# A change to a kernel

A Trainium2 kernel in raw Bass. Each change is traced through the code before it is run; then its result is given, and at the end why.

## The inputs

From the reference program:

~~~python
kernel_name = 'mk_early_fusion_d2_tok_img768_r4_3024fa'
~~~

The reference program's inputs, by name, type and shape:

~~~text
x: float32 [16, 3, 128, 128]
txt: float32 [16, 32, 192]
L0_tok_ln_weight: float32 [3840]
L0_tok_ln_bias: float32 [3840]
L0_tok_proj_weight: float32 [192, 3840]
L0_tok_proj_bias: float32 [192]
L0_attn_W_reduce: float32 [192, 96]
L0_attn_b_reduce: float32 [96]
L0_attn_W_qkv: float32 [96, 288]
L0_attn_b_qkv: float32 [288]
L0_attn_W_proj: float32 [96, 192]
L0_attn_b_proj: float32 [192]
L0_ffn_w_router: float32 [192, 8]
L0_ffn_wi: float32 [8, 192, 768]
L0_ffn_wo: float32 [8, 768, 192]
L1_attn_w_qkv: float32 [576, 192]
L1_attn_w_proj: float32 [192, 192]
L1_attn_b_proj: float32 [192]
L1_ffn_slot_params: float32 [192, 8, 4]
L1_ffn_scale: float32 []
L1_ffn_W_down: float32 [8, 192, 24]
L1_ffn_b_down: float32 [8, 24]
L1_ffn_W_up: float32 [8, 24, 192]
L1_ffn_b_up: float32 [8, 192]
~~~

## The kernel

This version passes the check below. Parts that the changes do not touch are left out, as marked.

~~~python
from contextlib import ExitStack
import concourse.bass as bass
from concourse import mybir
ALU = mybir.AluOpType
ACT = mybir.ActivationFunctionType
F32 = mybir.dt.float32
AX_X = mybir.AxisListType.X
B, C, IMG, PATCH = 16, 3, 128, 16
SIDE = IMG // PATCH
IMG_TOK = SIDE * SIDE
TXT_TOK = 32
N = IMG_TOK + TXT_TOK
D = 192
HD = D // 2
PAIRS = B // 2
PATCH_DIM = PATCH * PATCH * 5 * C
K_IN = C * PATCH * PATCH
K_HALO = C * 4 * PATCH
KT_IN = K_IN // 128
KT = KT_IN + 2
HALO2 = K_HALO - 128
W_TILES = 5 * KT_IN + 1
C1, HEADS0, HDIM0, SEGS = 96, 12, 8, 4
SEG = N // SEGS
GRP = 4
NGRP = HEADS0 // GRP
PADSEG = 32
SCALE0 = float(HDIM0) ** -0.5
E, F = 8, 768
S = 2 * N
CAP = int(2 * 1.25 * S / E)
PADCAP = 64
FT = F // 128
SLOTS = PAIRS * CAP
NS, PS_, HS = 8, 4, 24
NP = NS * PS_
LN_EPS = 1e-5
L1_EPS = 1e-12
L2_EPS = 1e-6
TINY = 1e-18
CONSTS = [("ident", 128), ("ones", 128), ("tri", 96), ("l1mask", 96), ("iota", CAP), ("vmask", 32),
# ... lines 42 to 46 left out
CONST_W = _at
def build(nc, xin, xhalo, txt, wtok, wtok2, lnw, lnb, tokbias, consts, wred, bred, wqkv0, bqkv0, wproj0, bproj0,
          wrouter, wi, wo, wq1, wkv1, wproj1, bproj1, slots, lscale, wdown, bdown, wup, bup, out):
    with ExitStack() as ctx:
        def sb(name, shape, dt=F32):
            return ctx.enter_context(nc.sbuf_tensor("sb_" + name, shape, dt))
        sems = {}
        def sem(name):
            if name not in sems:
                sems[name] = ctx.enter_context(nc.semaphore(name))
            return sems[name]
        PS = ctx.enter_context(nc.psum_tensor("banks", [128, 8, 512], F32))
        cst = sb("cst", [128, CONST_W])
        def const(name, rows=128):
            a, w = CONST_AT[name]
            return cst[0:rows, a:a + w]
        h = sb("h", [N, B, D])
        shared = sb("w_tok_e_out", [128, PAIRS * E // 2, D])
        w_tok = shared[:, 0:W_TILES]
        w_tok2 = sb("w_tok2", [HALO2, D])
        ln_w = sb("ln_w", [128, W_TILES + 1])
        ln_b = sb("ln_b", [128, W_TILES + 1])
        shared2 = sb("tok_xeT", [128, 2 * E * PAIRS * CAP])
# ... lines 70 to 85 left out
        stat6 = sb("stat6", [N, 4, 6])
        mv = sb("mv", [N, 4, 2])
        rs_tmp = sb("rs_tmp", [128, 8, 4])
        rs = sb("rs", [128, 4])
        xn = sb("xn", [N, 4, D])
        xnT = sb("xnT", [HD, 2, 2, 2 * N])
        xrT = sb("xrT", [C1, 2, 2 * N])
        xr_rep = sb("xr_rep", [C1, 2, 2 * SEGS, GRP, SEG])
        qT = sb("qT", [C1, 2, 2, SEGS, PADSEG])
# ... lines 95 to 98 left out
        shared4 = sb("hidT_attn", [128, 2 * FT * SLOTS])
        v_exp = shared4[0:GRP * SEG, 0:1536].rearrange("k (q p s c) -> k q p s c", q=2, p=2, s=SEGS)
        prob = shared4[:, 1536:1536 + 1152].rearrange("t (q g p k) -> t q g p k", q=2, g=NGRP, p=2)
        probT = shared4[0:GRP * SEG, 2688:2688 + 1536].rearrange("k (q p g t) -> k q p g t", q=2, p=2, g=NGRP)
        w_router = sb("w_router", [HD, 2, E])
        xn2 = sb("xn2", [N, B, D])
        logits = sb("logits", [N, B, E])
        r_top = sb("r_top", [N, 6, B])
        r_e = sb("r_e", [N, 6, B, E])
        slot_of = sb("slot_of", [N, B, E])
# ... lines 109 to 135 left out
        b_down = sb("b_down", [HD, 2])
        w_up = sb("w_up", [HD, 2, D])
        b_up = sb("b_up", [128, D])
        xs = sb("xs", [N, 4, D])
        xsT = sb("xsT", [HD, 2, 4 * N])
        cmb = sb("cmb", [N, 4, NP])
        c_st = sb("c_st", [N, 3, 4])
        cmbT = sb("cmbT", [128, 4, N])
        dspT = sb("dspT", [128, N])
        d_st = sb("d_st", [128, 3])
        dsp = sb("dsp", [N, 4 * NP])
        x_tT = shared3[:, 0:2 * B * NP].rearrange("k (a s) -> k a s", a=2)
        hidS = sb("hidS", [HD, 2, B * NP])
        y_t = shared2[:, 0:4 * D].rearrange("s (j d) -> s j d", j=4)
        ident = const("ident")
        ones = const("ones")
        def stand(eng):
            eng.sem_inc(sem("carried_" + ("ve" if eng is nc.vector else "pe")), 1)
        def flip(dst, src):
            rows = src.shape[0]
            return nc.tensor.transpose(dst, src, ident[0:rows, 0:rows])
        block = ctx.enter_context(nc.Block())
        @block.sync
        def _(sp):
            sp.dma_start(cst[:], consts).then_inc(sem("cst_in"), 16)
            sp.dma_start(ln_w[:], lnw).then_inc(sem("lnwb_in"), 16)
            sp.dma_start(ln_b[:], lnb).then_inc(sem("lnwb_in"), 16)
            sp.dma_start(tok_bias[:], tokbias.partition_broadcast(128)).then_inc(sem("tokbias_in"), 16)
            for c in range(3):
                a, b = c * 10, (c + 1) * 10 + (c == 2)
                sp.dma_start(w_tok[:, a:b], wtok[:, a:b]).then_inc(sem(f"wtok_in{c}"), 16)
            sp.dma_start(w_tok2[:], wtok2).then_inc(sem("wtok2_in"), 16)
            sp.dma_start(h[IMG_TOK:N], txt.rearrange("b t d -> t b d")).then_inc(sem("txt_in"), 16)
            for q in range(2):
                sp.dma_start(x_k[:, q, 0:KT - 1], xin[q]).then_inc(sem(f"x_in{q}"), 16)
                sp.dma_start(x_k[0:HALO2, q, KT - 1], xhalo[q]).then_inc(sem(f"x_in{q}"), 16)
            with sp.Fori(1, PAIRS // 2) as i:
                for q in range(2):
                    sp.wait_ge(sem("tok_ps"), i * 2 + (q - 1))
                    sp.dma_start(x_k[:, q, 0:KT - 1], xin[bass.ds(i * 2 + q, 1)]).then_inc(sem(f"x_in{q}"), 16)
                    sp.dma_start(x_k[0:HALO2, q, KT - 1], xhalo[bass.ds(i * 2 + q, 1)]).then_inc(sem(f"x_in{q}"), 16)
            n = 0
            for dst, src in [(w_red[:], wred), (b_red[:], bred), (w_qkv0[:], wqkv0), (b_qkv0[:], bqkv0),
                             (w_proj0[:], wproj0), (b_proj0[:], bproj0.partition_broadcast(N)),
                             (w_router[:], wrouter)]:
                sp.dma_start(dst, src).then_inc(sem("attn0_in"), 16)
            for dst, src in [(w_q1[:], wq1), (w_kv1[:], wkv1), (w_proj1[:], wproj1),
                             (b_proj1[:], bproj1.partition_broadcast(N)), (slot_raw[:], slots),
                             (l_scale[:], lscale.partition_broadcast(HD)), (w_down[:], wdown), (b_down[:], bdown),
                             (w_up[:], wup), (b_up[:], bup)]:
                sp.dma_start(dst, src).then_inc(sem("layer1_in"), 16)
            with sp.Fori(0, E // 2) as i:
                for q in range(2):
                    sp.wait_ge(sem("eo_ps"), i * 4 + 2 * q + 2)
                    sp.dma_start(wi_sl[:, q], wi[bass.ds(i * 2 + q, 1)]).then_inc(sem(f"wexp_in{q}"), 16)
                    sp.dma_start(wo_sl[:, q], wo[bass.ds(i * 2 + q, 1)]).then_inc(sem(f"wexp_in{q}"), 16)
            out_v = out.rearrange("b t d -> t b d")
            for b in range(0, B, 4):
                sp.wait_ge(sem("y_added"), b + 4)
                sp.dma_start(out_v[:, b:b + 4], h[:, b:b + 4]).then_inc(sem("stored"), 16)
            sp.wait_ge(sem("stored"), 16 * (B // 4))
        @block.gpsimd
        def _(gp):
            gp.memset(qT[:], 0.0).then_inc(sem("pads_zero"), 1)
            gp.wait_ge(sem("w_eff"), KT)
            gp.wait_ge(sem("bias_row_ps"), 1)
            gp.memset(shared[:], 0.0).then_inc(sem("pads_zero"), 1)
            gp.wait_ge(sem("cst_in"), 16)
            gp.tensor_copy(w_eff[:, :, D], const("mult")).then_inc(sem("mult_ready"), 1)
            gp.wait_ge(sem("attn0_in"), 16 * 7)
            with gp.Fori(0, B // 4) as i:
                gp.wait_ge(sem("a_xn"), i * 4 + 4)
                for p in range(4):
                    hp = h[:, bass.ds(i * 4 + p, 1), :]
                    gp.tensor_tensor(hp, hp, b_proj0[:].unsqueeze(1), ALU.add).then_inc(sem("h_biased"), 1)
                gp.wait_ge(sem("r_xn"), i * 4 + 4)
                gp.tensor_copy(xn2[:, bass.ds(i * 4, 4), :], xn[:]).then_inc(sem("r_kept"), 1)
            with gp.Fori(0, PAIRS // 2) as i:
                for q in range(2):
                    gp.wait_ge(sem("disp_ps"), i * 4 + 2 * q + 2)
                    if q == 0:
                        gp.wait_ge(sem("r_kept"), B // 4)
                    gp.tensor_copy(x_disp[:, q], xn2[:, bass.ds(i * 4 + 2 * q, 2), :]).then_inc(sem("xdisp"), 1)
            gp.wait_ge(sem("layer1_in"), 16 * 10)
            gp.wait_ge(sem("xeT"), 2 * PAIRS + 4)
            gp.memset(shared3[:], 0.0).then_inc(sem("pads_zero"), 1)
            with gp.Fori(0, B // 4) as i:
                gp.wait_ge(sem("b_xn"), i * 4 + 4)
                for p in range(4):
                    hp = h[:, bass.ds(i * 4 + p, 1), :]
                    gp.tensor_tensor(hp, hp, b_proj1[:].unsqueeze(1), ALU.add).then_inc(sem("h_biased"), 1)
        @block.tensor
        def _(pe):
# ... lines 229 to 257 left out
                                              start=(t == 0), stop=(t == KT - 1))
                    mm.then_inc(sem("tok_ps"), 1)
            pe.wait_ge(sem("attn0_in"), 16 * 7)
            pe.wait_ge(sem("pads_zero"), 2)
            with pe.Fori(0, B // 4) as i:
                for q in range(2):
                    pe.wait_ge(sem("a_xn"), i * 4 + 2 * q + 2)
                    for p in range(2):
                        for kh in range(2):
                            mm = flip(PS[0:HD, 4 * q, (kh * 2 + p) * N:(kh * 2 + p + 1) * N],
                                      xn[:, 2 * q + p, kh * HD:(kh + 1) * HD])
                    mm.then_inc(sem("a_xnT_ps"), 1)
                for q in range(2):
                    pe.wait_ge(sem("a_xnT"), i * 2 + q + 1)
# ... lines 272 to 289 left out
                for q in range(2):
# ... lines 291 to 293 left out
                    for g in range(NGRP):
                        if g == 2:
                            pe.wait_ge(sem("a_vexp"), i * 4 + 2 * q + 1)
                            stand(pe)
                        rows = slice(g * 32, g * 32 + 32)
# ... lines 299 to 302 left out
                                    qT[rows, q, p, s], k_exp[rows, q, :, p * N + s * SEG:p * N + (s + 1) * SEG],
                                    start=True, stop=True)
                    mm.then_inc(sem("a_s_ps"), 1)
                for q in range(2):
                    pe.wait_ge(sem("a_prob"), i * 2 + q + 1)
                    pe.wait_ge(sem("a_vexp"), i * 4 + 2 * q + 2)
                    for p in range(2):
                        for g in range(NGRP):
                            mm = flip(PS[0:GRP * SEG, 4 * q + (0 if p else 3), g * 128:(g + 1) * 128], prob[:, q, g, p])
# ... lines 312 to 325 left out
                        mm = nc.tensor.matmul(PS[0:N, 4 * q + 2, p * D:(p + 1) * D], oT[:, q, p * N:(p + 1) * N], w_proj0[:],
                                              start=True, stop=True)
                    mm.then_inc(sem("a_proj_ps"), 1)
                for q in range(2):
                    pe.wait_ge(sem("r_xn"), i * 4 + 2 * q + 2)
                    for p in range(2):
                        for kh in range(2):
                            mm = flip(PS[0:HD, 4 * q, (kh * 2 + p) * N:(kh * 2 + p + 1) * N],
                                      xn[:, 2 * q + p, kh * HD:(kh + 1) * HD])
                    mm.then_inc(sem("r_xnT_ps"), 1)
                for q in range(2):
                    pe.wait_ge(sem("r_xnT"), i * 2 + q + 1)
                    for p in range(2):
                        for kh in range(2):
                            mm = nc.tensor.matmul(PS[0:N, 4 * q + 1, p * E:(p + 1) * E], xnT[:, q, kh, p * N:(p + 1) * N],
                                                  w_router[:, kh], start=(kh == 0), stop=(kh == 1))
                    mm.then_inc(sem("r_logit_ps"), 1)
            pe.wait_ge(sem("r_choice"), 2)
            tri, one96 = const("tri", N), ones[0:N, 0:N]
            first, second = r_e[:, 2].rearrange("t (g p) e -> t p g e", p=2), r_e[:, 4].rearrange("t (g p) e -> t p g e", p=2)
# ... lines 346 to 354 left out
            with pe.Fori(0, PAIRS // 2) as i:
                for q in range(2):
# ... lines 357 to 359 left out
                    for dh in range(2):
# ... lines 361 to 364 left out
                        mm.then_inc(sem("disp_ps"), 1)
            pe.wait_ge(sem("xeT"), 2 * PAIRS + 4)
            with pe.Fori(0, E // 2) as i:
                for q in range(2):
# ... lines 369 to 456 left out
            with pe.Fori(0, 4) as i:
# ... lines 458 to 473 left out
                pe.wait_ge(sem("s_dspT"), i + 1)
                flip(PS[0:N, 4, 0:128], dspT[:]).then_inc(sem("s_dsp_ps"), 1)
                pe.wait_ge(sem("s_cmb"), i + 1)
                flip(PS[:, 5, 0:N], cmb[:].rearrange("t p n -> t (p n)")).then_inc(sem("s_cmbT_ps"), 1)
                pe.wait_ge(sem("s_dsp"), i + 1)
                for p in range(4):
# ... lines 480 to 507 left out
        def _(act):
            def rsqrt_seed(var, tmp, dst, eps, done):
                nc.scalar.activation(tmp, var, ACT.Ln, bias=eps).then_inc(sem("act_ln"), 1)
                act.wait_ge(sem("act_ln"), done)
                return nc.scalar.activation(dst, tmp, ACT.Exp, scale=-0.5)
# ... lines 513 to 524 left out
                               i * 2 + q + 1).then_inc(sem("tok_seed"), 1)
            LN0 = PAIRS
            act.wait_ge(sem("attn0_in"), 16 * 7)
            act.wait_ge(sem("pads_zero"), 2)
            with act.Fori(0, B // 4) as i:
                act.wait_ge(sem("a_mv"), i * 4 + 4)
                rsqrt_seed(mv[:, :, 1], rs_tmp[0:N, 0], rs_tmp[0:N, 1], eps[0:N],
                           i * 2 + LN0 + 1).then_inc(sem("a_seed"), 1)
                for q in range(2):
                    act.wait_ge(sem("a_xnT_ps"), i * 2 + q + 1)
                    nc.scalar.copy(xnT[:, q].rearrange("k a t -> k (a t)"), PS[0:HD, 4 * q, 0:4 * N]).then_inc(sem("a_xnT"), 1)
                for q in range(2):
                    act.wait_ge(sem("a_xr_ps"), i * 2 + q + 1)
                    nc.scalar.activation(xrT[:, q], PS[0:C1, 4 * q + 1, 0:2 * N], ACT.Identity, bias=b_red[:]
                                         ).then_inc(sem("a_xrT"), 1)
# ... lines 540 to 547 left out
                for q in range(2):
                    act.wait_ge(sem("a_sub"), i * 2 + q + 1)
                    nc.scalar.activation(prob[:, q], prob[:, q], ACT.Exp, scale=SCALE0).then_inc(sem("a_exp"), 1)
                for q in range(2):
                    for p in range(2):
                        act.wait_ge(sem("a_probT_ps"), i * 4 + 2 * q + p + 1)
                        nc.scalar.copy(probT[:, q, p].rearrange("k g t -> k (g t)"),
                                       PS[0:GRP * SEG, 4 * q + (0 if p else 3), 0:NGRP * 128]).then_inc(sem("a_probT"), 1)
                for q in range(2):
                    act.wait_ge(sem("a_oT_ps"), i * 2 + q + 1)
                    nc.scalar.activation(oT[:, q], PS[0:C1, 4 * q + 1, 0:2 * N], ACT.Identity, bias=b_qkv0[:, 2:3]
                                         ).then_inc(sem("a_oT"), 1)
                act.wait_ge(sem("r_mv"), i * 4 + 4)
                rsqrt_seed(mv[:, :, 1], rs_tmp[0:N, 0], rs_tmp[0:N, 1], eps[0:N],
                           i * 2 + LN0 + 2).then_inc(sem("r_seed"), 1)
                for q in range(2):
                    act.wait_ge(sem("r_xnT_ps"), i * 2 + q + 1)
                    nc.scalar.copy(xnT[:, q].rearrange("k a t -> k (a t)"), PS[0:HD, 4 * q, 0:4 * N]).then_inc(sem("r_xnT"), 1)
                for q in range(2):
                    act.wait_ge(sem("r_logit_ps"), i * 2 + q + 1)
                    nc.scalar.copy(logits[:, bass.ds(i * 4 + 2 * q, 2), :],
                                   PS[0:N, 4 * q + 1, 0:2 * E].rearrange("t (p e) -> t p e", p=2)).then_inc(sem("r_logit"), 1)
            LN1 = LN0 + 2 * (B // 4)
            act.wait_ge(sem("r_shift"), 1)
            nc.scalar.activation(r_e[:, 1], r_e[:, 0], ACT.Exp).then_inc(sem("r_exp"), 1)
            with act.Fori(0, PAIRS // 2) as i:
# ... lines 574 to 586 left out
            with act.Fori(0, B // 4) as i:
# ... lines 588 to 592 left out
                act.wait_ge(sem("b_mv"), i * 4 + 4)
                rsqrt_seed(mv[:, :, 1], rs_tmp[0:N, 0], rs_tmp[0:N, 1], eps[0:N], i + LN1 + 1).then_inc(sem("b_seed"), 1)
                for q in range(2):
                    act.wait_ge(sem("b_xnT_ps"), i * 2 + q + 1)
                    nc.scalar.copy(xnT[:, q].rearrange("k a t -> k (a t)"), PS[0:HD, 4 * q + 3, 0:4 * N]
                                   ).then_inc(sem("b_xnT"), 1)
                for q in range(2):
# ... lines 600 to 602 left out
                    act.wait_ge(sem("b_q_ps"), i * 2 + q + 1)
                    nc.scalar.copy(q1T[:, q].rearrange("k a t -> k (a t)"), PS[0:HD, 4 * q + 2, 0:4 * N]).then_inc(sem("b_q1T"), 1)
                for q in range(2):
                    act.wait_ge(sem("b_oT_ps"), i * 2 + q + 1)
# ... lines 607 to 609 left out
            act.wait_ge(sem("slot_ss"), 1)
            rsqrt_seed(slot_s[:, 0], slot_s[:, 1], slot_s[:, 2], 0.0, LN2 + 1).then_inc(sem("slot_seed"), 1)
            LN3 = LN2 + 1
            with act.Fori(0, 4) as i:
                act.wait_ge(sem("s_mv"), i * 4 + 4)
                rsqrt_seed(mv[:, :, 1], rs_tmp[0:N, 0], rs_tmp[0:N, 1], eps[0:N], i * 2 + LN3 + 1).then_inc(sem("s_seed"), 1)
                act.wait_ge(sem("s_varmax"), i + 1)
                rsqrt_seed(rs_tmp[0:N, 5], rs_tmp[0:N, 6], rs_tmp[0:N, 7], 0.0, i * 2 + LN3 + 2).then_inc(sem("s_seed"), 1)
                act.wait_ge(sem("s_xsT_ps"), i + 1)
                for kh in range(2):
                    nc.scalar.copy(xsT[:, kh], PS[0:HD, kh, 0:4 * N]).then_inc(sem("s_xsT"), 1)
                act.wait_ge(sem("s_dmax"), i + 1)
                nc.scalar.activation(dspT[:], PS[:, 3, 0:N], ACT.Exp, bias=d_st[:, 0:1],
# ... lines 623 to 625 left out
                act.wait_ge(sem("s_dsp_ps"), i + 1)
                nc.scalar.copy(dsp[:], PS[0:N, 4, 0:128]).then_inc(sem("s_dsp"), 1)
                act.wait_ge(sem("s_cmbT_ps"), i + 1)
                nc.scalar.copy(cmbT[:, bass.ds(i, 1), :], PS[:, 5:6, 0:N]).then_inc(sem("s_cmbT"), 1)
                act.wait_ge(sem("s_xt_ps"), i + 1)
                nc.scalar.copy(x_tT[:, :, bass.ds(i * 128, 128)], PS[0:HD, 6, 0:256].rearrange("k (a s) -> k a s", a=2)
                               ).then_inc(sem("s_xtT"), 1)
            for mh in range(2):
                act.wait_ge(sem("s_hid_ps"), mh + 1)
                nc.scalar.activation(hidS[:, mh], PS[0:HD, mh], ACT.Gelu, bias=b_down[:, mh:mh + 1]).then_inc(sem("s_gelu"), 1)
        @block.vector
        def _(ve):
            def refine(var, eps, seed, t, dst, base, per, i, k):
                def tick(ins, j):
                    ins.then_inc(sem("dve_newton"), 1)
                    ve.wait_ge(sem("dve_newton"), i * (4 * per) + (base + 4 * k + j))
                tick(ve.scalar_tensor_tensor(t[0], var, eps, seed, ALU.add, ALU.mult), 1)
                tick(ve.tensor_tensor(t[1], t[0], seed, ALU.mult), 2)
                tick(ve.tensor_scalar(t[2], t[1], -0.5, 1.5, ALU.mult, ALU.add), 3)
                tick(ve.tensor_tensor(dst, t[2], seed, ALU.mult), 4)
            ve.sem_inc(sem("e_out"), 4)
            ve.memset(eps_col[:, 0:1], LN_EPS).then_inc(sem("eps_ready"), 1)
            ve.memset(eps_col[:, 1:2], 0.0).then_inc(sem("eps_ready"), 1)
            ve.wait_ge(sem("lnwb_in"), 32)
# ... lines 650 to 696 left out
                                                tok_mid[rows], st[rows, 9:10], bias_row[rows], ALU.mult, ALU.add
                                                ).then_inc(sem("h_tok"), 1)
            NW0 = 4 * PAIRS
            def moments(i, np_, name, base, per):
                stand(ve)
                for p in range(np_):
                    ve.bn_stats(stat6[:, p], h[:, bass.ds(i * np_ + p, 1), :].rearrange("t b d -> t (b d)")
                                ).then_inc(sem("stat6"), 1)
                for p in range(np_):
                    ve.wait_ge(sem("stat6"), i * per + (base + p + 1))
                    stand(ve)
                    ve.bn_aggr(mv[:, p], stat6[:, p]).then_inc(sem(name + "_mv"), 1)
            def normalize(i, np_, name, dst, scale):
                for p in range(np_):
                    ve.tensor_scalar(dst[:, p], h[:, bass.ds(i * np_ + p, 1), :].rearrange("t b d -> t (b d)"),
                                     mv[:, p, 0:1], scale[0:N, p:p + 1], ALU.subtract, ALU.mult).then_inc(sem(name), 1)
            tmp4 = [rs_tmp[0:N, 2], rs_tmp[0:N, 3], rs_tmp[0:N, 4]]
            ve.wait_ge(sem("txt_in"), 16)
            ve.wait_ge(sem("h_tok"), B)
            ve.wait_ge(sem("attn0_in"), 16 * 7)
            hm = const("headmask", C1).unsqueeze(2).to_broadcast([C1, GRP, 2 * N])
            vm = const("vmask", GRP * SEG)
            every_key = [128, NGRP, 2 * GRP, SEG]
            with ve.Fori(0, B // 4) as i:
                moments(i, 4, "a", 0, 8)
                ve.wait_ge(sem("a_seed"), i + 1)
                refine(mv[:, :, 1], LN_EPS, rs_tmp[0:N, 1], tmp4, rs[0:N], NW0, 2, i, 0)
                normalize(i, 4, "a_xn", xn, rs)
                for q in range(2):
                    ve.wait_ge(sem("a_qk_ps"), i * 2 + q + 1)
                    ve.scalar_tensor_tensor(k_exp[:, q], PS[0:C1, 4 * q, 2 * N:4 * N].unsqueeze(1).to_broadcast([C1, GRP, 2 * N]),
                                            b_qkv0[:, 1:2], hm, ALU.add, ALU.mult).then_inc(sem("a_kexp"), 1)
                for q in range(2):
                    for p in range(2):
                        ve.wait_ge(sem("a_v_ps"), i * 4 + 2 * q + p + 1)
                        ve.tensor_tensor(v_exp[:, q, p].rearrange("k s (g c) -> k (s g) c", g=NGRP),
                                         PS[0:GRP * SEG, 4 * q + 2 + p, 0:SEGS * C1].rearrange("k (a c) -> k a c", c=32),
                                         vm.unsqueeze(1).to_broadcast([GRP * SEG, SEGS * NGRP, 32]), ALU.mult
                                         ).then_inc(sem("a_vexp"), 1)
                for q in range(2):
                    s_ps = PS[:, 4 * q:4 * q + NGRP, 0:2 * GRP * SEG].rearrange("q g (h k) -> q g h k", k=SEG)
# ... lines 738 to 740 left out
                    ve.wait_ge(sem("a_max"), i * 2 + q + 1)
                    ve.tensor_tensor(pr, s_ps, smax[:, q].unsqueeze(3).to_broadcast(every_key), ALU.subtract
                                     ).then_inc(sem("a_sub"), 1)
                for q in range(2):
                    pr = prob[:, q].rearrange("q g p (h k) -> q g (p h) k", k=SEG)
                    ve.wait_ge(sem("a_exp"), i * 2 + q + 1)
                    ve.tensor_reduce(ssum[:, q], pr, AX_X, ALU.add).then_inc(sem("a_sum"), 1)
                    ve.wait_ge(sem("a_sum"), i * 4 + 2 * q + 1)
                    ve.reciprocal(ssum[:, q], ssum[:, q]).then_inc(sem("a_sum"), 1)
                    ve.wait_ge(sem("a_sum"), i * 4 + 2 * q + 2)
                    ve.tensor_tensor(pr, pr, ssum[:, q].unsqueeze(3).to_broadcast(every_key), ALU.mult
                                     ).then_inc(sem("a_prob"), 1)
                for q in range(2):
                    ve.wait_ge(sem("a_proj_ps"), i * 2 + q + 1)
                    ve.wait_ge(sem("h_biased"), i * 4 + 4)
                    hp = h[:, bass.ds(i * 4 + 2 * q, 2), :]
                    ve.tensor_tensor(hp, hp, PS[0:N, 4 * q + 2, 0:2 * D].rearrange("t (p d) -> t p d", p=2), ALU.add
                                     ).then_inc(sem("a_h"), 1)
                ve.wait_ge(sem("a_h"), i * 2 + 2)
                moments(i, 4, "r", 4, 8)
                ve.wait_ge(sem("r_seed"), i + 1)
                refine(mv[:, :, 1], LN_EPS, rs_tmp[0:N, 1], tmp4, rs[0:N], NW0, 2, i, 1)
                normalize(i, 4, "r_xn", xn, rs)
                ve.wait_ge(sem("r_kept"), i + 1)
                ve.wait_ge(sem("r_xnT_ps"), i * 2 + 2)
            NW1 = NW0 + 8 * (B // 4)
            def wide(x):
                return x.unsqueeze(2).to_broadcast([N, B, E])
            step = [0]
            def then(ins):
                step[0] += 1
                ins.then_inc(sem("r_step"), 1)
                ve.wait_ge(sem("r_step"), step[0])
            rev = const("rev", N).unsqueeze(1).to_broadcast([N, B, E])
            ve.wait_ge(sem("r_logit"), PAIRS)
            then(ve.tensor_reduce(r_top[:, 0], logits[:], AX_X, ALU.max))
            ve.tensor_tensor(r_e[:, 0], logits[:], wide(r_top[:, 0]), ALU.subtract).then_inc(sem("r_shift"), 1)
            def pick(src, best, tmp, dst):
                then(ve.tensor_tensor(tmp, src, wide(best), ALU.is_equal))
                then(ve.tensor_tensor(tmp, tmp, rev, ALU.mult))
                then(ve.tensor_reduce(r_top[:, 1], tmp, AX_X, ALU.max))
                return ve.tensor_tensor(dst, tmp, wide(r_top[:, 1]), ALU.is_equal)
# ... lines 783 to 799 left out
            iota = const("iota", N).unsqueeze(1).to_broadcast([N, E, CAP])
            def place(b):
                return slot_of[:, bass.ds(b, 1), :].rearrange("t b e -> t (b e)").unsqueeze(2).to_broadcast([N, E, CAP])
            with ve.Fori(0, PAIRS // 2) as i:
                for q in range(2):
                    ve.wait_ge(sem("disp_ps"), i * 4 + 2 * q + 2)
                    for p in range(2):
                        ve.tensor_tensor(onehot[:, q, p].rearrange("t (e c) -> t e c", e=E), iota,
                                         place(i * 4 + (2 * q + p)), ALU.is_equal).then_inc(sem("onehot"), 1)
            ve.wait_ge(sem("pads_zero"), 2)
            with ve.Fori(0, E // 2) as i:
                for q in range(2):
                    for half in range(2):
# ... lines 813 to 817 left out
                            ).then_inc(sem("e_out"), 1)
            ve.wait_ge(sem("layer1_in"), 16 * 10)
            l1m = const("l1mask", HD)
            ve.wait_ge(sem("pads_zero"), 3)
            with ve.Fori(0, B // 4) as i:
                for q in range(2):
                    for p in range(2):
# ... lines 825 to 833 left out
                    ve.tensor_tensor(hp, hp, PS[0:N, 4 * q + 2, 0:2 * D].rearrange("t (p d) -> t p d", p=2), ALU.add
                                     ).then_inc(sem("moe_h"), 1)
                ve.wait_ge(sem("moe_h"), i * 2 + 2)
                moments(i, 4, "b", 4 * B // 2, 4)
                ve.wait_ge(sem("b_seed"), i + 1)
                refine(mv[:, :, 1], LN_EPS, rs_tmp[0:N, 1], tmp4, rs[0:N], NW1, 1, i, 0)
                normalize(i, 4, "b_xn", xn, rs)
# ... lines 841 to 891 left out
            for a in range(2):
                ve.tensor_tensor(slot_n[:, a].rearrange("k (n s) -> k n s", n=NS),
                                 slot_raw[:, a].rearrange("k (n s) -> k n s", n=NS),
                                 slot_s[:, 5, a * PS_:(a + 1) * PS_].unsqueeze(1).to_broadcast([HD, NS, PS_]), ALU.mult
                                 ).then_inc(sem("slot_n"), 1)
            ve.wait_ge(sem("b_h"), PAIRS)
            tmp4 = [rs_tmp[0:N, 2], rs_tmp[0:N, 3], rs_tmp[0:N, 4]]
            with ve.Fori(0, 4) as i:
                moments(i, 4, "s", 3 * B, 4)
                ve.wait_ge(sem("s_mv"), i * 4 + 4)
                ve.tensor_scalar(rs_tmp[0:N, 5], mv[:, :, 1], TINY, None, ALU.max).then_inc(sem("s_varmax"), 1)
                ve.wait_ge(sem("s_varmax"), i + 1)
                ve.wait_ge(sem("s_seed"), i * 2 + 2)
                refine(mv[:, :, 1], LN_EPS, rs_tmp[0:N, 1], tmp4, rs[0:N], NW3, 2, i, 0)
                refine(rs_tmp[0:N, 5], 0.0, rs_tmp[0:N, 7], tmp4, rs_tmp[0:N, 6], NW3, 2, i, 1)
                def tick(ins, j):
                    ins.then_inc(sem("s_scale"), 1)
                    ve.wait_ge(sem("s_scale"), i * 5 + j)
# ... lines 910 to 950 left out
def constants():
# ... lines 952 to 958 left out
    c["iota"] = np.tile(np.arange(CAP), (128, 1))
    c["vmask"] = (r[:GRP * SEG, None] // SEG == r[None, :32] // HDIM0)
    c["upmask"] = np.concatenate([(r[:HD, None] // HS + mh * 4 == r[None, :NS]) for mh in range(2)], axis=1)
    c["rev"] = np.tile(E - np.arange(E), (128, 1))
# ... lines 963 to 965 left out
    m[:KT_IN] = np.tile((1 + inner[:, None] + inner[None, :]).reshape(-1), C).reshape(KT_IN, 128)
# ... lines 967 to 973 left out
    return out
def halo(t):
    import numpy as np
    return np.concatenate([t[..., 1:-1, 0], t[..., 1:-1, -1], t[..., 0, 1:-1], t[..., -1, 1:-1]], axis=-1)
def kernel(**inputs):
# ... lines 979 to 982 left out
    P = PATCH
# ... lines 984 to 992 left out
    def fold(t):
        t = t.reshape(-1, P, P, 5, C).transpose(3, 4, 1, 2, 0)
        win = np.zeros((5, C, P + 2, P + 2, t.shape[-1]), np.float32)
        for s, (dy, dx) in enumerate([(0, 0), (0, -1), (0, 1), (-1, 0), (1, 0)]):
            win[s, :, 1 + dy:1 + dy + P, 1 + dx:1 + dx + P] = t[s]
        inn = win[:, :, 1:-1, 1:-1].reshape(5, KT_IN, 128, -1).transpose(2, 1, 0, 3).reshape(128, 5 * KT_IN, -1)
        ring = [win[1][:, 1:-1, 0], win[2][:, 1:-1, -1], win[3][:, 0, 1:-1], win[4][:, -1, 1:-1]]
        ring = np.stack(ring, 1).reshape(K_HALO, -1)
        return np.concatenate([inn, ring[:128, None]], 1), ring[128:]
    wtok, wtok2 = fold(v["L0_tok_proj_weight"])
    def columns(t):
        a, b = fold(t[None])
        out = np.zeros((128, W_TILES + 1), np.float32)
        out[:, :W_TILES] = a[..., 0]
        out[:HALO2, W_TILES] = b[:, 0]
        return out
    def halves(w):
        return w.reshape(2, HD, -1).transpose(1, 0, 2)
    wqkv1 = v["L1_attn_w_qkv"].T
    arrays = {
# ... lines 1013 to 1026 left out
        "bup": np.tile(np.repeat(v["L1_ffn_b_up"], PS_, axis=0), (4, 1)),
# ... lines 1028 to 1030 left out
    for name, a in arrays.items():
        a = np.ascontiguousarray(a)
        feeds[f"in_{name}"] = a
        args[name] = nc.dram_tensor(f"in_{name}", a.shape, F32, kind="ExternalInput").ap()
    args["out"] = nc.dram_tensor("out_0", (B, N, D), F32, kind="ExternalOutput").ap()
# ... lines 1036 to 1039 left out
~~~

## The check

Each version is built for the chip and then run in the instruction-level simulator with its race detector on. The run must end, and the outputs must be finite and agree with the reference within bounds. A version can fail by a data race, a semaphore race, a deadlock, NaN or inf, wrong values, a read of memory that it has not written, or a refusal by the build. The simulator fills memory that was never written with NaN and refuses most reads of bytes that still belong to an earlier tile. The race detector takes semaphore waits and drains, with what follows from them, as order. Queue order serves between TensorE's matmuls and transposes, except in the row-tile case below; on another engine it does not order a compute instruction's write after an earlier compute instruction's read, whatever the distance. It also counts as data races, when nothing orders them, two engines on one PSUM bank and 32-partition quadrant, reads included; two matmuls from different row tiles of one tiling mode into one bank and quadrant; and two Pool instructions in which different Q7 cores both read or both write the same 16 partitions, the cores being counted from each operand's start partition. A wait on an engine's compute instruction covers its earlier compute instructions. Most reads of SBUF or PSUM bytes last written under another tensor's name are refused, padding included.

## Change 1, to the kernel above

~~~diff
--- before.py
+++ after.py
@@ -60,7 +60,8 @@
         def const(name, rows=128):
             a, w = CONST_AT[name]
             return cst[0:rows, a:a + w]
-        h = sb("h", [N, B, D])
+        h_all = sb("h", [N, B + 8, D])
+        h = h_all[:, 4:4 + B]
         shared = sb("w_tok_e_out", [128, PAIRS * E // 2, D])
         w_tok = shared[:, 0:W_TILES]
         w_tok2 = sb("w_tok2", [HALO2, D])
@@ -88,6 +89,7 @@
         rs_tmp = sb("rs_tmp", [128, 8, 4])
         rs = sb("rs", [128, 4])
         xn = sb("xn", [N, 4, D])
+        xnr = sb("xnr", [N, 4, D])
         xnT = sb("xnT", [HD, 2, 2, 2 * N])
         xrT = sb("xrT", [C1, 2, 2 * N])
         xr_rep = sb("xr_rep", [C1, 2, 2 * SEGS, GRP, SEG])
@@ -101,8 +103,10 @@
         prob = shared4[:, 1536:1536 + 1152].rearrange("t (q g p k) -> t q g p k", q=2, g=NGRP, p=2)
         probT = shared4[0:GRP * SEG, 2688:2688 + 1536].rearrange("k (q p g t) -> k q p g t", q=2, p=2, g=NGRP)
         w_router = sb("w_router", [HD, 2, E])
-        xn2 = sb("xn2", [N, B, D])
-        logits = sb("logits", [N, B, E])
+        xn2_all = sb("xn2", [N, B + 4, D])
+        xn2 = xn2_all[:, 4:]
+        logits_all = sb("logits", [N, B + 4, E])
+        logits = logits_all[:, 4:]
         r_top = sb("r_top", [N, 6, B])
         r_e = sb("r_e", [N, 6, B, E])
         slot_of = sb("slot_of", [N, B, E])
@@ -136,8 +140,8 @@
         b_down = sb("b_down", [HD, 2])
         w_up = sb("w_up", [HD, 2, D])
         b_up = sb("b_up", [128, D])
-        xs = sb("xs", [N, 4, D])
-        xsT = sb("xsT", [HD, 2, 4 * N])
+        xs = shared2[0:N, 768:1536].rearrange("t (p d) -> t p d", p=4)
+        xsT = shared2[0:HD, 1536:1536 + 8 * N].rearrange("k (a t) -> k a t", a=2)
         cmb = sb("cmb", [N, 4, NP])
         c_st = sb("c_st", [N, 3, 4])
         cmbT = sb("cmbT", [128, 4, N])
@@ -145,7 +149,7 @@
         d_st = sb("d_st", [128, 3])
         dsp = sb("dsp", [N, 4 * NP])
         x_tT = shared3[:, 0:2 * B * NP].rearrange("k (a s) -> k a s", a=2)
-        hidS = sb("hidS", [HD, 2, B * NP])
+        hidS = shared4[0:HD, 4608:4608 + 2 * B * NP].rearrange("k (a s) -> k a s", a=2)
         y_t = shared2[:, 0:4 * D].rearrange("s (j d) -> s j d", j=4)
         ident = const("ident")
         ones = const("ones")
@@ -197,24 +201,29 @@
         @block.gpsimd
         def _(gp):
             gp.memset(qT[:], 0.0).then_inc(sem("pads_zero"), 1)
+            gp.memset(h_all[:, 0:4], 0.0).then_inc(sem("pads_zero"), 1)
+            gp.memset(h_all[:, B + 4:B + 8], 0.0).then_inc(sem("pads_zero"), 1)
             gp.wait_ge(sem("w_eff"), KT)
             gp.wait_ge(sem("bias_row_ps"), 1)
             gp.memset(shared[:], 0.0).then_inc(sem("pads_zero"), 1)
             gp.wait_ge(sem("cst_in"), 16)
             gp.tensor_copy(w_eff[:, :, D], const("mult")).then_inc(sem("mult_ready"), 1)
             gp.wait_ge(sem("attn0_in"), 16 * 7)
+            def keep_normalized(i):
+                gp.wait_ge(sem("r_xn"), i * 4 + 4)
+                gp.tensor_copy(xn2_all[:, bass.ds(i * 4, 4), :], xnr[:]).then_inc(sem("r_kept"), 1)
             with gp.Fori(0, B // 4) as i:
                 gp.wait_ge(sem("a_xn"), i * 4 + 4)
                 for p in range(4):
-                    hp = h[:, bass.ds(i * 4 + p, 1), :]
+                    hp = h_all[:, bass.ds(i * 4 + (4 + p), 1), :]
                     gp.tensor_tensor(hp, hp, b_proj0[:].unsqueeze(1), ALU.add).then_inc(sem("h_biased"), 1)
-                gp.wait_ge(sem("r_xn"), i * 4 + 4)
-                gp.tensor_copy(xn2[:, bass.ds(i * 4, 4), :], xn[:]).then_inc(sem("r_kept"), 1)
+                keep_normalized(i)
+            keep_normalized(B // 4)
             with gp.Fori(0, PAIRS // 2) as i:
                 for q in range(2):
                     gp.wait_ge(sem("disp_ps"), i * 4 + 2 * q + 2)
                     if q == 0:
-                        gp.wait_ge(sem("r_kept"), B // 4)
+                        gp.wait_ge(sem("r_kept"), B // 4 + 1)
                     gp.tensor_copy(x_disp[:, q], xn2[:, bass.ds(i * 4 + 2 * q, 2), :]).then_inc(sem("xdisp"), 1)
             gp.wait_ge(sem("layer1_in"), 16 * 10)
             gp.wait_ge(sem("xeT"), 2 * PAIRS + 4)
@@ -258,7 +267,25 @@
                                               start=(t == 0), stop=(t == KT - 1))
                     mm.then_inc(sem("tok_ps"), 1)
             pe.wait_ge(sem("attn0_in"), 16 * 7)
-            pe.wait_ge(sem("pads_zero"), 2)
+            pe.wait_ge(sem("pads_zero"), 4)
+            def route_products(i):
+                for q in range(2):
+                    pe.wait_ge(sem("r_xn"), i * 4 + 2 * q + 2)
+                    if not isinstance(i, int):
+                        pe.wait_ge(sem("a_vexp"), i * 4 + 2 * q + 2)
+                    for p in range(2):
+                        for kh in range(2):
+                            mm = flip(PS[0:HD, 4 * q + 3, (kh * 2 + p) * N:(kh * 2 + p + 1) * N],
+                                      xnr[:, 2 * q + p, kh * HD:(kh + 1) * HD])
+                    mm.then_inc(sem("r_xnT_ps"), 1)
+                for q in range(2):
+                    pe.wait_ge(sem("r_xnT"), i * 2 + q + 1)
+                    for p in range(2):
+                        for kh in range(2):
+                            mm = nc.tensor.matmul(PS[0:N, 4 * q + 3, 4 * N + p * E:4 * N + (p + 1) * E],
+                                                  xnT[:, q, kh, p * N:(p + 1) * N], w_router[:, kh],
+                                                  start=(kh == 0), stop=(kh == 1))
+                    mm.then_inc(sem("r_logit_ps"), 1)
             with pe.Fori(0, B // 4) as i:
                 for q in range(2):
                     pe.wait_ge(sem("a_xn"), i * 4 + 2 * q + 2)
@@ -303,8 +330,10 @@
                                     qT[rows, q, p, s], k_exp[rows, q, :, p * N + s * SEG:p * N + (s + 1) * SEG],
                                     start=True, stop=True)
                     mm.then_inc(sem("a_s_ps"), 1)
+                route_products(i)
                 for q in range(2):
                     pe.wait_ge(sem("a_prob"), i * 2 + q + 1)
+                    pe.wait_ge(sem("r_logit"), i * 2 + q + 1)
                     pe.wait_ge(sem("a_vexp"), i * 4 + 2 * q + 2)
                     for p in range(2):
                         for g in range(NGRP):
@@ -326,20 +355,7 @@
                         mm = nc.tensor.matmul(PS[0:N, 4 * q + 2, p * D:(p + 1) * D], oT[:, q, p * N:(p + 1) * N], w_proj0[:],
                                               start=True, stop=True)
                     mm.then_inc(sem("a_proj_ps"), 1)
-                for q in range(2):
-                    pe.wait_ge(sem("r_xn"), i * 4 + 2 * q + 2)
-                    for p in range(2):
-                        for kh in range(2):
-                            mm = flip(PS[0:HD, 4 * q, (kh * 2 + p) * N:(kh * 2 + p + 1) * N],
-                                      xn[:, 2 * q + p, kh * HD:(kh + 1) * HD])
-                    mm.then_inc(sem("r_xnT_ps"), 1)
-                for q in range(2):
-                    pe.wait_ge(sem("r_xnT"), i * 2 + q + 1)
-                    for p in range(2):
-                        for kh in range(2):
-                            mm = nc.tensor.matmul(PS[0:N, 4 * q + 1, p * E:(p + 1) * E], xnT[:, q, kh, p * N:(p + 1) * N],
-                                                  w_router[:, kh], start=(kh == 0), stop=(kh == 1))
-                    mm.then_inc(sem("r_logit_ps"), 1)
+            route_products(B // 4)
             pe.wait_ge(sem("r_choice"), 2)
             tri, one96 = const("tri", N), ones[0:N, 0:N]
             first, second = r_e[:, 2].rearrange("t (g p) e -> t p g e", p=2), r_e[:, 4].rearrange("t (g p) e -> t p g e", p=2)
@@ -525,14 +541,31 @@
                                i * 2 + q + 1).then_inc(sem("tok_seed"), 1)
             LN0 = PAIRS
             act.wait_ge(sem("attn0_in"), 16 * 7)
-            act.wait_ge(sem("pads_zero"), 2)
-            with act.Fori(0, B // 4) as i:
+            act.wait_ge(sem("pads_zero"), 4)
+            def norm_seed(i):
                 act.wait_ge(sem("a_mv"), i * 4 + 4)
                 rsqrt_seed(mv[:, :, 1], rs_tmp[0:N, 0], rs_tmp[0:N, 1], eps[0:N],
                            i * 2 + LN0 + 1).then_inc(sem("a_seed"), 1)
+            def route_seed(i):
+                act.wait_ge(sem("r_mv"), i * 4 + 4)
+                rsqrt_seed(mv[:, :, 1], rs_tmp[0:N, 0], rs_tmp[0:N, 1], eps[0:N],
+                           i * 2 + LN0 + 2).then_inc(sem("r_seed"), 1)
+            def route_drain(i):
+                for q in range(2):
+                    act.wait_ge(sem("r_xnT_ps"), i * 2 + q + 1)
+                    nc.scalar.copy(xnT[:, q].rearrange("k a t -> k (a t)"), PS[0:HD, 4 * q + 3, 0:4 * N]
+                                   ).then_inc(sem("r_xnT"), 1)
+                for q in range(2):
+                    act.wait_ge(sem("r_logit_ps"), i * 2 + q + 1)
+                    nc.scalar.copy(logits_all[:, bass.ds(i * 4 + 2 * q, 2), :],
+                                   PS[0:N, 4 * q + 3, 4 * N:4 * N + 2 * E].rearrange("t (p e) -> t p e", p=2)
+                                   ).then_inc(sem("r_logit"), 1)
+            norm_seed(0)
+            with act.Fori(0, B // 4) as i:
                 for q in range(2):
                     act.wait_ge(sem("a_xnT_ps"), i * 2 + q + 1)
                     nc.scalar.copy(xnT[:, q].rearrange("k a t -> k (a t)"), PS[0:HD, 4 * q, 0:4 * N]).then_inc(sem("a_xnT"), 1)
+                route_seed(i)
                 for q in range(2):
                     act.wait_ge(sem("a_xr_ps"), i * 2 + q + 1)
                     nc.scalar.activation(xrT[:, q], PS[0:C1, 4 * q + 1, 0:2 * N], ACT.Identity, bias=b_red[:]
@@ -548,6 +581,8 @@
                 for q in range(2):
                     act.wait_ge(sem("a_sub"), i * 2 + q + 1)
                     nc.scalar.activation(prob[:, q], prob[:, q], ACT.Exp, scale=SCALE0).then_inc(sem("a_exp"), 1)
+                route_drain(i)
+                norm_seed(i + 1)
                 for q in range(2):
                     for p in range(2):
                         act.wait_ge(sem("a_probT_ps"), i * 4 + 2 * q + p + 1)
@@ -557,17 +592,9 @@
                     act.wait_ge(sem("a_oT_ps"), i * 2 + q + 1)
                     nc.scalar.activation(oT[:, q], PS[0:C1, 4 * q + 1, 0:2 * N], ACT.Identity, bias=b_qkv0[:, 2:3]
                                          ).then_inc(sem("a_oT"), 1)
-                act.wait_ge(sem("r_mv"), i * 4 + 4)
-                rsqrt_seed(mv[:, :, 1], rs_tmp[0:N, 0], rs_tmp[0:N, 1], eps[0:N],
-                           i * 2 + LN0 + 2).then_inc(sem("r_seed"), 1)
-                for q in range(2):
-                    act.wait_ge(sem("r_xnT_ps"), i * 2 + q + 1)
-                    nc.scalar.copy(xnT[:, q].rearrange("k a t -> k (a t)"), PS[0:HD, 4 * q, 0:4 * N]).then_inc(sem("r_xnT"), 1)
-                for q in range(2):
-                    act.wait_ge(sem("r_logit_ps"), i * 2 + q + 1)
-                    nc.scalar.copy(logits[:, bass.ds(i * 4 + 2 * q, 2), :],
-                                   PS[0:N, 4 * q + 1, 0:2 * E].rearrange("t (p e) -> t p e", p=2)).then_inc(sem("r_logit"), 1)
-            LN1 = LN0 + 2 * (B // 4)
+            route_seed(B // 4)
+            route_drain(B // 4)
+            LN1 = LN0 + 2 * (B // 4) + 2
             act.wait_ge(sem("r_shift"), 1)
             nc.scalar.activation(r_e[:, 1], r_e[:, 0], ACT.Exp).then_inc(sem("r_exp"), 1)
             with act.Fori(0, PAIRS // 2) as i:
@@ -697,18 +724,18 @@
                                                 tok_mid[rows], st[rows, 9:10], bias_row[rows], ALU.mult, ALU.add
                                                 ).then_inc(sem("h_tok"), 1)
             NW0 = 4 * PAIRS
-            def moments(i, np_, name, base, per):
+            def moments(i, np_, name, base, per, at=4):
                 stand(ve)
                 for p in range(np_):
-                    ve.bn_stats(stat6[:, p], h[:, bass.ds(i * np_ + p, 1), :].rearrange("t b d -> t (b d)")
+                    ve.bn_stats(stat6[:, p], h_all[:, bass.ds(i * np_ + (at + p), 1), :].rearrange("t b d -> t (b d)")
                                 ).then_inc(sem("stat6"), 1)
                 for p in range(np_):
                     ve.wait_ge(sem("stat6"), i * per + (base + p + 1))
                     stand(ve)
                     ve.bn_aggr(mv[:, p], stat6[:, p]).then_inc(sem(name + "_mv"), 1)
-            def normalize(i, np_, name, dst, scale):
+            def normalize(i, np_, name, dst, scale, at=4):
                 for p in range(np_):
-                    ve.tensor_scalar(dst[:, p], h[:, bass.ds(i * np_ + p, 1), :].rearrange("t b d -> t (b d)"),
+                    ve.tensor_scalar(dst[:, p], h_all[:, bass.ds(i * np_ + (at + p), 1), :].rearrange("t b d -> t (b d)"),
                                      mv[:, p, 0:1], scale[0:N, p:p + 1], ALU.subtract, ALU.mult).then_inc(sem(name), 1)
             tmp4 = [rs_tmp[0:N, 2], rs_tmp[0:N, 3], rs_tmp[0:N, 4]]
             ve.wait_ge(sem("txt_in"), 16)
@@ -717,11 +744,20 @@
             hm = const("headmask", C1).unsqueeze(2).to_broadcast([C1, GRP, 2 * N])
             vm = const("vmask", GRP * SEG)
             every_key = [128, NGRP, 2 * GRP, SEG]
-            with ve.Fori(0, B // 4) as i:
-                moments(i, 4, "a", 0, 8)
+            def norm_rest(i):
                 ve.wait_ge(sem("a_seed"), i + 1)
                 refine(mv[:, :, 1], LN_EPS, rs_tmp[0:N, 1], tmp4, rs[0:N], NW0, 2, i, 0)
                 normalize(i, 4, "a_xn", xn, rs)
+            def route_norm(i):
+                moments(i, 4, "r", 4, 8, at=0)
+                ve.wait_ge(sem("r_seed"), i + 1)
+                refine(mv[:, :, 1], LN_EPS, rs_tmp[0:N, 1], tmp4, rs[0:N], NW0, 2, i, 1)
+                normalize(i, 4, "r_xn", xnr, rs, at=0)
+            ve.wait_ge(sem("pads_zero"), 4)
+            moments(0, 4, "a", 0, 8)
+            norm_rest(0)
+            with ve.Fori(0, B // 4) as i:
+                route_norm(i)
                 for q in range(2):
                     ve.wait_ge(sem("a_qk_ps"), i * 2 + q + 1)
                     ve.scalar_tensor_tensor(k_exp[:, q], PS[0:C1, 4 * q, 2 * N:4 * N].unsqueeze(1).to_broadcast([C1, GRP, 2 * N]),
@@ -741,6 +777,7 @@
                     ve.wait_ge(sem("a_max"), i * 2 + q + 1)
                     ve.tensor_tensor(pr, s_ps, smax[:, q].unsqueeze(3).to_broadcast(every_key), ALU.subtract
                                      ).then_inc(sem("a_sub"), 1)
+                moments(i + 1, 4, "a", 0, 8)
                 for q in range(2):
                     pr = prob[:, q].rearrange("q g p (h k) -> q g (p h) k", k=SEG)
                     ve.wait_ge(sem("a_exp"), i * 2 + q + 1)
@@ -750,20 +787,19 @@
                     ve.wait_ge(sem("a_sum"), i * 4 + 2 * q + 2)
                     ve.tensor_tensor(pr, pr, ssum[:, q].unsqueeze(3).to_broadcast(every_key), ALU.mult
                                      ).then_inc(sem("a_prob"), 1)
+                ve.wait_ge(sem("a_xnT_ps"), i * 2 + 2)
+                norm_rest(i + 1)
                 for q in range(2):
                     ve.wait_ge(sem("a_proj_ps"), i * 2 + q + 1)
                     ve.wait_ge(sem("h_biased"), i * 4 + 4)
                     hp = h[:, bass.ds(i * 4 + 2 * q, 2), :]
                     ve.tensor_tensor(hp, hp, PS[0:N, 4 * q + 2, 0:2 * D].rearrange("t (p d) -> t p d", p=2), ALU.add
                                      ).then_inc(sem("a_h"), 1)
-                ve.wait_ge(sem("a_h"), i * 2 + 2)
-                moments(i, 4, "r", 4, 8)
-                ve.wait_ge(sem("r_seed"), i + 1)
-                refine(mv[:, :, 1], LN_EPS, rs_tmp[0:N, 1], tmp4, rs[0:N], NW0, 2, i, 1)
-                normalize(i, 4, "r_xn", xn, rs)
                 ve.wait_ge(sem("r_kept"), i + 1)
                 ve.wait_ge(sem("r_xnT_ps"), i * 2 + 2)
-            NW1 = NW0 + 8 * (B // 4)
+                ve.wait_ge(sem("a_h"), i * 2 + 2)
+            route_norm(B // 4)
+            NW1 = NW0 + 8 * (B // 4) + 8
             def wide(x):
                 return x.unsqueeze(2).to_broadcast([N, B, E])
             step = [0]
@@ -806,7 +842,7 @@
                     for p in range(2):
                         ve.tensor_tensor(onehot[:, q, p].rearrange("t (e c) -> t e c", e=E), iota,
                                          place(i * 4 + (2 * q + p)), ALU.is_equal).then_inc(sem("onehot"), 1)
-            ve.wait_ge(sem("pads_zero"), 2)
+            ve.wait_ge(sem("pads_zero"), 4)
             with ve.Fori(0, E // 2) as i:
                 for q in range(2):
                     for half in range(2):
@@ -818,7 +854,7 @@
                             ).then_inc(sem("e_out"), 1)
             ve.wait_ge(sem("layer1_in"), 16 * 10)
             l1m = const("l1mask", HD)
-            ve.wait_ge(sem("pads_zero"), 3)
+            ve.wait_ge(sem("pads_zero"), 5)
             with ve.Fori(0, B // 4) as i:
                 for q in range(2):
                     for p in range(2):
@@ -834,7 +870,7 @@
                     ve.tensor_tensor(hp, hp, PS[0:N, 4 * q + 2, 0:2 * D].rearrange("t (p d) -> t p d", p=2), ALU.add
                                      ).then_inc(sem("moe_h"), 1)
                 ve.wait_ge(sem("moe_h"), i * 2 + 2)
-                moments(i, 4, "b", 4 * B // 2, 4)
+                moments(i, 4, "b", 2 * B + 8, 4)
                 ve.wait_ge(sem("b_seed"), i + 1)
                 refine(mv[:, :, 1], LN_EPS, rs_tmp[0:N, 1], tmp4, rs[0:N], NW1, 1, i, 0)
                 normalize(i, 4, "b_xn", xn, rs)
@@ -897,7 +933,7 @@
             ve.wait_ge(sem("b_h"), PAIRS)
             tmp4 = [rs_tmp[0:N, 2], rs_tmp[0:N, 3], rs_tmp[0:N, 4]]
             with ve.Fori(0, 4) as i:
-                moments(i, 4, "s", 3 * B, 4)
+                moments(i, 4, "s", 3 * B + 8, 4)
                 ve.wait_ge(sem("s_mv"), i * 4 + 4)
                 ve.tensor_scalar(rs_tmp[0:N, 5], mv[:, :, 1], TINY, None, ALU.max).then_inc(sem("s_varmax"), 1)
                 ve.wait_ge(sem("s_varmax"), i + 1)
~~~

### Trace

1. Hunks in order.
- `h` becomes `h_all[:, 4:20]` of 24 rows.
- New tile `xnr`.
- `xn2` and `logits` get four front rows.
- `xs` and `xsT` move into `shared2`, and `hidS` into `shared4`.
- gpsimd: two pad memsets, `keep_normalized` on `xnr`, one extra call after the loop, `r_kept` wait 5.
- PE: `pads_zero` 4; `route_products` moved into bank 4q+3 before the probT flips, plus a fifth call; new `r_logit` wait.
- ACT: `norm_seed`, `route_seed` and `route_drain` skewed, plus extra calls; LN1 gains 2.
- Vector: `moments`/`normalize` take `at`; `norm_rest` runs one group ahead and `route_norm` one behind; NW1 gains 8; `pads_zero` 4/4/5; stat6 bases 2B+8 and 3B+8.

2. Indices. Route at `at=0` reads `h_all[i*4+p]`. i=0 reads rows 0..3 (zero pad), i=1 reads rows 4..7 (group 0), and i=4 reads rows 16..19 (group 3). `moments(i + 1, ...)` at `at=4` with i=3 reads rows 20..23, the rear pad, below 24. `xn2_all` and `logits_all` at i*4 put group i-1 in its proper place, and group 3 arrives only at call 4. The pads are written by memsets 2 and 3, and vector waits for `pads_zero` 4. Indices close.

3. Tick counts.
- stat6: a(0) 1..4, r(0) 5..8, a(1) 9..12, r(3) 29..32, a(4) 33..36, r(4) 37..40. The b base is 2*16+8=40, then 16 more gives 56 = 3B+8.
- dve_newton: NW0=32, r(4) ends at 32+32+8=72=NW1.
- act_ln: norm_seed(4) waits LN0+9, route_seed(4) LN0+10, so LN1 agrees.
- pads_zero: qT, two pads and `shared` make 4; `shared3` makes 5.

4. Can `mv`, `rs_tmp`, `rs` race in the skew? bn_aggr r(i) follows `ve.wait_ge(sem("a_seed"), i + 1)`, so ACT has read mv. norm_seed(i+1) waits for `a_mv`, which follows the r refinement and normalization. Newton waits cover the earlier vector reads of `rs` and `rs_tmp`, and the `stat6` waits those of `mv`. It closes.

5. `xn` and `xnr`. xn for i+1 is written after `a_xnT_ps` i*2+2; gpsimd no longer reads xn. xnr for i+1 is written after `r_kept` i+1 and `r_xnT_ps` i*2+2. gpsimd biases group i+1 only after its `a_xn`, hence after the vector reads. Route reads group i after the closing `a_h` i*2+2. These close.

6. Bank 4q+3. The v product for p=1 lies there until `a_vexp` i*4+2q+2, for which route_products waits in the loop. Transposes use columns 0..383 and logits 384..399, in a 512-column bank. Logit matmuls wait for `r_xnT`; each p group finishes before the next start clears bits. The p=0 probT flip waits for `r_logit` i*2+q+1. In iteration 0 those are 1 and 2. Inside the loop it closes.

7. The removed PE block also carried a wait on `r_xn` after `a_h`. Does bank 4q+2 lose protection, since proj is read by the vector add and the next v product overwrites it? `a_xn` of i+1 now precedes that add. But ACT runs `route_seed(i)` before `a_xrT`, and it waits for `r_mv`, which vector raises only after the previous add and its `a_h` wait. The PE lines between are left out; the v product needs data ACT makes after that seed, as no printed vector or gpsimd line makes it. This suggests an order, though the hidden lines cannot be checked.

8. Deadlock? Vector route_norm(0) needs `r_seed` 1. ACT reaches it after `a_xnT_ps` 1 and 2, which PE raises from `a_xn` 4 and `pads_zero` 4. Mid-loop, ACT norm_seed(i+1) needs `a_mv`, raised after `a_sub`, while route_drain needs only route_products, which precede the `a_prob` wait. No cycle is found.

9. Consumers of the skewed outputs. `r_logit` is raised twice per route_drain: i=0 gives 1,2 (pad group), i=1 gives 3,4 (group 0), i=2 gives 5,6 (group 1), i=3 gives 7,8 (group 2), and call 4 gives 9,10 (group 3). The consumer is unchanged: `ve.wait_ge(sem("r_logit"), PAIRS)` with PAIRS=8, followed by `then(ve.tensor_reduce(r_top[:, 0], logits[:], AX_X, ALU.max))`, which reads all 16 rows. Eight is met while group 3 is missing.

10. Does anything else on vector order group 3? After the loop come `route_norm(B // 4)`, Python definitions, and that wait. route_norm(4) waits for `r_seed` 5, raised by `route_seed(B // 4)` before `route_drain(B // 4)`. The drain needs `r_xnT_ps` 9, for which PE needs `r_xn` 18, raised by route_norm(4)'s own last instructions. So ACT's writes to `logits_all[:, 16:20]` come after those normalizations, with no edge to or from the vector reduction. ACT waits next on vector at `r_shift`, after the writes. Write and read of the same SBUF bytes are unordered.

11. The same read would in practice find rows 12..15 of `logits` before their only writer, so NaN fill would also enter r_top and the shift. The unordered pair exists on every schedule; the NaN depends on the read coming first, which the long PE/ACT chain makes likely.

12. Remaining places. gpsimd's `r_kept` was raised to 5, the adjustment `r_logit` lacks. `xs` in `shared2` columns 768..1535 and `xsT` at 1536..2303 fit 7680 and miss y_t at 0..767. `hidS` ends at 4608+1024=5632, below 5760. SBUF grows by 12416 bytes and loses 10240, a net 2176 per partition; the total cannot be formed.

13. Weighing: counters, skew and bank reuse hold as far as printed, but the stale threshold of 8 on `r_logit` releases the logit reduction two increments early. The forecast is a data race on `logits` between the ACT copy for group 3 and the vector max; NaN from unwritten rows is the second candidate.

Verdict before the run: it fails with a data race (chance of passing: 3 in 100).

### Result

The version read memory that it had not written, or went out of bounds.

~~~text
RuntimeError: Attempt to read data for sbuf tensor sb_logits (id: 42) accessed memory that's partially uninitialized
~~~

## Trying a fix

Step 9 of the trace found this fault. The view `logits` of the tile that the message names, `sb_logits`, is read whole once `r_logit` reaches `PAIRS`, 8, while group 3 is written only by the fifth drain, at counts 9 and 10. The reduction therefore has to wait for 10, which is `PAIRS + 2`.

~~~diff
--- before.py
+++ after.py
@@ -809,5 +809,5 @@
                 ve.wait_ge(sem("r_step"), step[0])
             rev = const("rev", N).unsqueeze(1).to_broadcast([N, B, E])
-            ve.wait_ge(sem("r_logit"), PAIRS)
+            ve.wait_ge(sem("r_logit"), PAIRS + 2)
             then(ve.tensor_reduce(r_top[:, 0], logits[:], AX_X, ALU.max))
             ve.tensor_tensor(r_e[:, 0], logits[:], wide(r_top[:, 0]), ALU.subtract).then_inc(sem("r_shift"), 1)
~~~

The drains raise `r_logit` ten times, so the new count is reachable, and it orders all of ACT's logit copies before the reduction and the later subtraction. The last drain needs only `route_norm(B // 4)`, which vector has already issued, so no cycle arises and no space is added. The risk is a second fault that the early stop hid: left-out lines that reuse a bank, or the tiles moved into `shared2` and `shared4`. Chance of passing: 83 in 100.

The patched version passed the check.

The run confirms that a wait for 10 closes the read of unwritten rows and that no second fault was hidden; nothing ran on a chip. The patch cures the fault and gives up no part of the change. No other printed place needs mending. The forecast's "needs only `route_norm(B // 4)`" is too narrow: the last drain also waits for PE's `r_xnT_ps` and `r_logit_ps`.

## Why change 1 failed

A semaphore wait by itself orders only the increments that its count takes in, and what is ordered before them. The Trainium skill's overview page gives the base of this: the engines run in parallel and synchronize only through semaphores. Before the change, four passes of two copies each made `PAIRS` the full total, so the same line covered every row of `logits`. A chip would be harmed too, since the reduction could take stale bytes for the last four batches; not run.

The trace in hindsight. Steps 9 and 10 found the real cause, and their counts hold. The error is in the ranking of steps 11 and 13. Step 11 saw that the rows would likely be read before their writer, but took the result to be that "NaN fill would also enter r_top", and step 13 put the data race first. The check as stated fails a read of memory that the version has not written, so the read itself can stop the run before any NaN reaches an output.

The code also showed which access likely comes first. `r_logit` already stands at 8 when vector's loop ends, because the PE waits for it before the last probT flips, while the final copies lie several PE and ACT steps behind the normalizations. The unordered pair is real, but the missing data was the fault reported. Both have the same origin, and the patched version's wait for 10 removes both.

To carry over. When a software-pipelined stage gains an extra call and its first call handles padding, recount every later consumer's threshold on that stage's semaphore. If the rows released early have no earlier writer, forecast a read of unwritten memory ahead of a race when the writer lies a long chain behind the reader.
